# A change to a kernel

A Trainium2 kernel in raw Bass. Each change is traced through the code before it is run; then its result is given, and at the end why.

## The inputs

From the reference program:

~~~python
kernel_name = 'mk_sandwich_d1_jaxref_r8_98fb61'
~~~

The reference program's inputs, by name, type and shape:

~~~text
L0_attn_x: float32 [1, 2048, 128]
L0_attn_W_hg: float32 [256, 128]
L0_attn_W_out: float32 [128, 128]
L0_ffn_wqkv: float32 [2, 128, 1536]
L0_ffn_q_scale: float32 [2, 64]
L0_ffn_k_scale: float32 [2, 64]
L0_ffn_wo: float32 [2, 512, 128]
L0_ffn_ln_g: float32 [2, 128]
L0_ffn_ln_b: float32 [2, 128]
L0_ffn_w1: float32 [2, 128, 682]
L0_ffn_b1: float32 [2, 682]
L0_ffn_w2: float32 [2, 341, 128]
L0_ffn_b2: float32 [2, 128]
~~~

## The kernel

This version passes the check below. Parts that the changes do not touch are left out, as marked.

~~~python
from contextlib import ExitStack
import numpy as np
import concourse.bass as bass
from concourse import mybir
F32 = mybir.dt.float32
F32R = mybir.dt.float32r
BF16 = mybir.dt.bfloat16
I32 = mybir.dt.int32
ALU = mybir.AluOpType
ACT = mybir.ActivationFunctionType
AX = mybir.AxisListType
P = 128
DIM = 128
N = 2048
HEADS, DH, WINDOW = 8, 64, 64
INNER = HEADS * DH
PAIRS = HEADS // 2
HID = int(DIM * 4 * 2 / 3)
DEPTH = 2
TILES = N // P
GT = 4
GROUPS = TILES // GT
GTOK = GT * P
LAST = DEPTH * GROUPS
CHUNKS = [(0, 128), (128, 128), (256, HID - 256)]
TAIL = HID - 256
TABW = 4 * DH
MASKED = -1.0e30
LN_EPS = 1e-5
NORM_FLOOR = 1e-24
RSQRT_SEED = 0x5F3759DF
CHAIN = {0: 5, 1: 6}
# ... lines 33 to 39 left out
    scale = base[None, :] ** power[:, None]
# ... lines 41 to 52 left out
def sandwich_kernel(nc, x, w_hg_t, w_out_t, wqkv, wo, ln_g, ln_b, w1, b1, w2, b2,
                    tables, head_scales, consts, out):
    ctx = ExitStack()
    with ctx:
        def sb(name, shape, dt=F32):
            return ctx.enter_context(nc.sbuf_tensor(name, shape, dt))
        def sem(name):
            return ctx.enter_context(nc.semaphore(name))
        group_in = nc.dram_tensor("group_in", (LAST, 1 + GTOK, DIM), F32, kind="Internal").ap()
        def tiles_of(ap):
            return ap.rearrange("(k p) d -> p k d", p=P)
        def group_tiles(ap, g):
            return ap[:, GT * g:GT * g + GT, :] if isinstance(g, int) else ap[:, bass.ds(GT * g, GT), :]
# ... lines 66 to 68 left out
        ident = const[:, 0:P]
# ... lines 70 to 81 left out
        wo_sb = [sb(f"wo_sb{l}", [P, 4, DIM]) for l in range(DEPTH)]
        w2_sb = [sb(f"w2_sb{l}", [P, 3, DIM]) for l in range(DEPTH)]
        lngb = [sb(f"lngb{l}", [P, 2]) for l in range(DEPTH)]
        b1_sb = [sb(f"b1_sb{l}", [P, 6]) for l in range(DEPTH)]
        head_scale = sb("head_scale", [P, TABW])
        x_in = sb("x_in", [P, TILES, DIM])
        normed = sb("normed", [P, TILES, DIM])
# ... lines 89 to 97 left out
        x_res = sb("x_res", [P, GT, DIM])
# ... lines 99 to 118 left out
        probs_t = sb("probs_t", [P, HEADS, P])
        o_tok = sb("o_tok", [P, INNER])
        o_t = sb("o_t", [P, 4, P])
        x_attn = sb("x_attn", [P, GT + 1, DIM])
        x_early = sb("x_early", [P, 2, DIM])
        h2 = sb("h2", [P, GT, DIM])
        h2_t = sb("h2_t", [P, GTOK])
        h2_hi, h2_lo = sb("h2_hi", [P, GTOK], F32R), sb("h2_lo", [P, GTOK], F32R)
        gelu_g = sb("gelu_g", [P, 3, GTOK])
        gated = sb("gated", [P, 3, GTOK])
        y = sb("y", [P, GT, DIM])
        y_out = sb("y_out", [P, GT, DIM])
# ... lines 131 to 133 left out
        bank = [ctx.enter_context(nc.psum_tensor(f"bank{i}", [P, 512], F32)) for i in range(4)]
        upper = ctx.enter_context(nc.psum_tensor("upper", [P, 4, 512], F32))
# ... lines 136 to 140 left out
        misc_bank = bank[7]
        pt_bank = s_bank
        o_bank = bank[2]
        up_bank = [(bank[3], bank[4]), (bank[0], bank[1]), (bank[7], bank[2])]
        ht_bank, h2t_bank = bank[3], bank[4]
# ... lines 146 to 159 left out
        early_moved = sem("early_moved")
# ... lines 161 to 171 left out
        h2_var, h2_floored, h2_dev = sem("h2_var"), sem("h2_floored"), sem("h2_dev")
        y_var, y_floored, y_dev = sem("y_var"), sem("y_floored"), sem("y_dev")
        qt_done, kt_done, q_saved, k_saved, v_saved = sem("qt_done"), sem("kt_done"), sem("q_saved"), sem("k_saved"), sem("v_saved")
        s_done, max_ready, exp_done = sem("s_done"), sem("max_ready"), sem("exp_done")
        pt_done, pt_saved0, pt_saved1 = sem("pt_done"), sem("pt_saved0"), sem("pt_saved1")
        pv_done, o_ready, ot_done, ot_saved = sem("pv_done"), sem("o_ready"), sem("ot_done"), sem("ot_saved")
        wo_done, xa_ready = sem("wo_done"), sem("xa_ready")
        h2_in, carry_in, h2_ready = sem("h2_in"), sem("carry_in"), sem("h2_ready")
        h2t_done, h2t_saved, h2_split = sem("h2t_done"), sem("h2t_saved"), sem("h2_split")
        up_done, gelu_done, gated_done = sem("up_done"), sem("gelu_done"), sem("gated_done")
        down_done, y_read, y_ready = sem("down_done"), sem("y_read"), sem("y_ready")
        out_ready, stored = sem("out_ready"), sem("stored")
        FIRST_LAYER = 32 * GROUPS
        y_normed = sem("y_normed")
# ... lines 186 to 188 left out
        def need(eng, s, value):
            if isinstance(value, int) and value <= 0:
                return
            eng.wait_ge(s, value)
            if eng.engine == mybir.EngineType.SP and not isinstance(value, int):
                settle(eng)
# ... lines 195 to 204 left out
                    self.first = self.t % TILES == 0
                else:
                    self.valid, self.layer, self.first = True, layer, False
        def passes(eng, body, steps=None):
            body(-1, 0)
            body(0, 0)
            for layer in range(DEPTH):
                G0, G1 = GROUPS * layer + 1, GROUPS * (layer + 1) - 1
                if steps:
                    steps.enter()
                with eng.Fori(G0, G1) as G:
                    if steps:
                        steps.at(G - G0, CHAIN[layer])
                    body(G, layer)
                if steps:
                    steps.leave(G1 - G0)
                body(G1, layer)
                body(G1 + 1, layer)
        class Steps:
            def __init__(self, eng, s):
                self.eng, self.sem, self.base, self.n = eng, s, 0, 0
            def mark(self, ins):
# ... lines 227 to 243 left out
        PIECES = 5
        @block.sync
        def _(sp):
# ... lines 247 to 282 left out
            def load_residual(G, j):
                need(sp, xa_ready, GT * (G - 1) + j + 1)
                sp.dma_start(x_res[:, j, :], group_in[G, 1 + j * P:1 + (j + 1) * P, :]).then_inc(res_in[j], 16)
            def load_h2(F):
                need(sp, xa_ready, GT * F + GT)
                need(sp, early_moved, F + 1)
                sp.dma_start(h2[0:1, :, 64:128], x_attn[P - 1:P, 0:GT, 64:128]).then_inc(h2_in, 16)
                sp.dma_start(h2[:, :, 0:64], x_attn[:, 1:GT + 1, 0:64]).then_inc(h2_in, 16)
                sp.dma_start(h2[1:113, :, 64:128], x_attn[0:112, 1:GT + 1, 64:128]).then_inc(h2_in, 16)
                sp.dma_start(h2[113:128, :, 64:128], x_attn[112:127, 1:GT + 1, 64:128]).then_inc(h2_in, 16)
            def load_carry(F):
                need(sp, h2_in, 64 * (F + 1))
                ends = isinstance(F, int) and F % GROUPS == GROUPS - 1
                last = zeros[P - 1:P, 64:128] if ends else x_attn[P - 1:P, GT, 64:128]
                sp.dma_start(x_attn[P - 1:P, 0, 64:128], last).then_inc(carry_in, 16)
            def store(F, layer):
                if layer == 0:
                    need(sp, y_ready, F + 1)
                    sp.dma_start(tiles_of(group_in[F + GROUPS, 1:1 + GTOK, :]), y[:, :, :]).then_inc(stored, 16)
                    if not (isinstance(F, int) and F == GROUPS - 1):
                        sp.dma_start(group_in[F + GROUPS + 1, 0:1, :], y[P - 1:P, GT - 1, :]).then_inc(stored, 16)
                else:
                    need(sp, out_ready, F - GROUPS + 1)
                    sp.dma_start(by_group(out)[F - GROUPS], y_out[:, :, :]).then_inc(stored, 16)
                need(sp, carry_in, 16 * (F + 1))
            def store_mixed(g):
                sp.dma_start(tiles_of(group_in[g, 1:1 + GTOK, :]), group_tiles(normed, g)).then_inc(xf_stored, 16)
                if not (isinstance(g, int) and g == GROUPS - 1):
                    src = normed[P - 1:P, GT * g + GT - 1, :]
                    sp.dma_start(group_in[g + 1, 0:1, :], src).then_inc(xf_stored, 16)
# ... lines 313 to 322 left out
            sp.wait_ge(xf_ready, GROUPS)
            store_mixed(GROUPS - 1)
            sp.wait_ge(xf_stored, 16 * (2 * GROUPS - 1))
            def body(G, layer):
                number = isinstance(G, int)
                for j in range(GT):
                    cur = At(G, j, 0, layer)
                    if j == 0 and not (number and not 0 <= G < LAST - 1):
                        load_tables(G + 1)
                        if layer == 0 or (number and G <= GROUPS):
                            need(sp, stored, 16 + 32 * (G - 1))
                        else:
                            sp.wait_ge(stored, FIRST_LAYER)
                        load_group(G + 1)
                    ffn = j == 0 and not (number and G < 1)
                    if ffn:
                        load_h2(G - 1)
                    if cur.valid and not (number and cur.t < GT):
                        load_residual(cur.group, cur.slot)
                    if cur.valid:
                        need(sp, pv_done, cur.t - 3)
                        need(sp, v_saved, cur.t + 1)
                        sp.dma_start(v_mid[cur.slot][0:64, :], v_tok[(cur.slot - 1) % GT][64:128, :]).then_inc(v_mid_in[cur.slot], 16)
                        sp.dma_start(v_mid[cur.slot][64:128, :], v_tok[cur.slot][0:64, :]).then_inc(v_mid_in[cur.slot], 16)
                    if ffn:
                        load_carry(G - 1)
                        if number and G == LAST:
                            store(LAST - 2, DEPTH - 1)
                if not (number and (G < 1 or G == LAST - 1)):
                    store(G - 1, (G - 1) // GROUPS if number else layer)
            passes(sp, body)
            sp.wait_ge(stored, FIRST_LAYER + 16 * GROUPS)
        @block.gpsimd
        def _(pool):
# ... lines 357 to 389 left out
            def deviation_roots(n, variance_in, floored_in, done):
                pool.wait_ge(variance_in, n)
                pool.tensor_tensor(floored[:, 2 * HEADS:], mean_var[:, 0:GT, 1], eps[:, :], ALU.add).then_inc(floored_in, 1)
                pool.wait_ge(floored_in, n)
                pool.tensor_tensor(rn[:, 2 * HEADS:], floored[:, 2 * HEADS:], minus_half[:, 0:GT], ALU.pow).then_inc(done, 1)
            pool.wait_ge(init_done, 5)
            def body(G, layer):
                number = isinstance(G, int)
                for j in range(GT):
                    cur = At(G, j, 0, layer)
                    t = cur.t
                    if cur.valid:
                        pool.wait_ge(q_rot, 2 * (t + 1))
                        pool.wait_ge(k_rot, 2 * (t + 1))
                        need(pool, kt_done, t - 1)
                        pool.tensor_tensor(rot[cur.par][:, :, 0:32], rot_cos[:, :, 0:32], rot_sin[:, :, 32:64], ALU.add).then_inc(rot_added, 1)
                        pool.tensor_tensor(rot[cur.par][:, :, 32:64], rot_cos[:, :, 32:64], rot_sin[:, :, 0:32], ALU.add).then_inc(rot_added, 1)
                    if not (number and not 0 <= G < LAST - 1):
                        scale_table(G + 1, j)
                    if cur.valid:
                        norm_roots(t)
                    if j == 1 and not (number and G < 1):
                        deviation_roots(G, h2_var, h2_floored, h2_dev)
                    if j == 3 and (G > GROUPS if number else layer == DEPTH - 1):
                        deviation_roots(G - GROUPS, y_var, y_floored, y_dev)
                    if cur.valid:
                        pool.wait_ge(rn_ready, t + 1)
                        pool.wait_ge(rot_added, 2 * (t + 1))
                        pool.tensor_tensor(rot[cur.par][:, :, :], rot[cur.par][:, :, :],
                                           rn[:, 0:2 * HEADS].unsqueeze(2).broadcast_to([P, 2 * HEADS, DH]),
                                           ALU.mult).then_inc(rot_scaled, 1)
                    if not number and layer == 0 and j == 2:
                        low_half(G)
                    if cur.valid and cur.slot == 0 and not (number and G < 0):
                        pool.wait_ge(k_saved, t)
                        pool.wait_ge(s_done, 2 * (t - GT + 1))
                        settle(pool)
                        if cur.first:
                            pool.memset(k_t[:, :, 0:WINDOW], 0.0).then_inc(k_carried, 1)
                        else:
                            pool.tensor_copy(k_t[:, :, 0:WINDOW], k_t[:, :, GTOK:GTOK + WINDOW]).then_inc(k_carried, 1)
                    if j == 3 and (G > GROUPS if number else layer == DEPTH - 1):
                        g = G - 1 - GROUPS
                        pool.wait_ge(y_normed, g + 1)
                        pool.tensor_tensor(y_out[:, :, :], y_out[:, :, :], group_tiles(x_in, g), ALU.add).then_inc(out_ready, 1)
            passes(pool, body)
        W_IN = 16 * DEPTH * 12
        @block.tensor
        def _(pe):
            def product3(out_ap, lhs, rhs, lhs_lo, rhs_lo, rhs_lo_ready=None):
                pe.matmul(out_ap, lhs, rhs, start=True, stop=False)
                pe.matmul(out_ap, lhs_lo, rhs, start=False, stop=False)
# ... lines 442 to 488 left out
                        h = half * HEADS + 2 * p
                        last = pe.transpose(b[:, p * P:(p + 1) * P], rot[a.par][:, h:h + 2, :].rearrange("p h d -> p (h d)"), ident)
                    last.then_inc(ready, 1)
            def transpose_o(a):
                pe.wait_ge(o_ready, a.t + 1)
                need(pe, xa_ready, a.t)
                for c in range(4):
                    last = pe.transpose(misc_bank[:, c * P:(c + 1) * P], o_tok[:, c * P:(c + 1) * P], ident)
                last.then_inc(ot_done, 1)
            def project_qkv(a):
                pe.wait_ge(ht_hi, a.group + 1)
                pe.wait_ge(ht_lo, a.group + 1)
                need(pe, q_rot, 2 * a.t)
                need(pe, k_rot, 2 * a.t)
# ... lines 503 to 511 left out
            def transpose_probs(a, half):
                pe.wait_ge(exp_done, 2 * a.t + 1 + half)
                for h in range(4 * half, 4 * half + 4):
                    last = pe.transpose(pt_bank[half][:, (h % 4) * P:(h % 4 + 1) * P], probs[:, h, :], ident)
                last.then_inc(pt_done, 1)
            def project_out(a):
                pe.wait_ge(ot_saved, a.t + 1)
                for c in range(4):
                    last = pe.matmul(misc_bank[:, 0:DIM], o_t[:, c, :], wo_sb[a.layer][:, c, :],
                                     start=(c == 0), stop=(c == 3))
                last.then_inc(wo_done, 1)
            def scores(a):
                if a.slot == 0:
# ... lines 525 to 557 left out
            def transpose_h2(F):
                pe.wait_ge(h2_ready, F + 1)
                for k in range(GT):
                    last = pe.transpose(h2t_bank[:, k * P:(k + 1) * P], h2[:, k, :], ident)
                last.then_inc(h2t_done, 1)
            def feed_forward(F, layer, t_now):
                taken = min(t_now, DEPTH * TILES) if isinstance(F, int) else t_now
                pe.wait_ge(h2t_saved, 2 * F + 1)
                for c, (c0, cn) in enumerate(CHUNKS):
                    if c == 1:
                        pe.wait_ge(q_rot, 2 * taken)
                        pe.wait_ge(k_rot, 2 * taken)
                        pe.wait_ge(squared, 2 * taken)
                    if c == 2:
                        pe.wait_ge(ot_saved, min(t_now - 3, DEPTH * TILES) if isinstance(F, int) else t_now - 3)
                        pe.wait_ge(xa_ready, min(t_now - 4, DEPTH * TILES) if isinstance(F, int) else t_now - 4)
                        pe.wait_ge(o_ready, min(t_now - 2, DEPTH * TILES) if isinstance(F, int) else t_now - 2)
                    cols = [slice(part * HID + c0, part * HID + c0 + cn) for part in range(2)]
                    for part, (b, w) in enumerate(zip(up_bank[c], cols)):
                        if c == 0 and part == 1:
                            pe.wait_ge(h2t_saved, 2 * F + 2)
                            settle(pe)
                        pe.matmul(b[0:cn, :], w1_hi[layer][:, w], h2_hi[:, :], start=True, stop=False)
                        pe.matmul(b[0:cn, :], w1_lo[layer][:, w], h2_hi[:, :], start=False, stop=False)
                    if c == 0:
                        pe.wait_ge(h2_split, F + 1)
                        settle(pe)
                    for b, w in zip(up_bank[c], cols):
                        last = pe.matmul(b[0:cn, :], w1_hi[layer][:, w], h2_lo[:, :], start=False, stop=True)
                    last.then_inc(up_done, 1)
                for c, (c0, cn) in enumerate(CHUNKS):
                    pe.wait_ge(gated_done, 3 * F + c + 1)
                    for k in range(GT):
                        rows = cn + 1 if c == 2 else cn
                        last = pe.matmul(y_bank[:, k * P:(k + 1) * P], gated[0:rows, c, k * P:(k + 1) * P],
                                         w2_sb[layer][0:rows, c, :], start=(c == 0 and k == 0), stop=(c == 2),
                                         skip_group_check=True)
                last.then_inc(down_done, 1)
            pe.wait_ge(init_done, 5)
            pe.wait_ge(const_bf, 3)
            pe.wait_ge(w_ffn_in, W_IN)
            pe.wait_ge(low_split, PIECES)
            transpose_inputs(0)
            def body(G, layer):
                number = isinstance(G, int)
                if number and G == GROUPS - 1:
                    pe.wait_ge(w_high, 2 * DEPTH)
                    pe.wait_ge(w_split, 4)
                for j in range(GT):
                    cur, prev, mid, done, after = (At(G, j, back, layer) for back in range(5))
                    ffn = j == 2 and not (number and G < 1)
                    if cur.valid:
                        project_qkv(cur)
                    if after.valid:
                        project_out(after)
                    if mid.valid:
                        transpose_probs(mid, 0)
                        transpose_probs(mid, 1)
                    if prev.valid:
                        if j == 3:
                            pe.wait_ge(y_read, G + 1)
                        transpose_qk(prev)
                    if done.valid:
                        transpose_o(done)
                    if mid.valid:
                        mix_values(mid)
                    if prev.valid:
                        pe.wait_ge(q_saved, prev.t + 1)
                        pe.wait_ge(k_saved, prev.t + 1)
                    if j == 0 and not (number and not 0 <= G < LAST - 1):
                        transpose_inputs(G + 1)
                    if ffn:
                        transpose_h2(G - 1)
                    if prev.valid:
                        scores(prev)
                    if ffn:
                        feed_forward(G - 1, (G - 1) // GROUPS if number else layer, cur.t + 1 if not number
                                     else min(cur.t + 1, DEPTH * TILES + 4))
            passes(pe, body)
        @block.scalar
        def _(act):
            act.wait_ge(w_mix_in, 32)
# ... lines 640 to 684 left out
            def exponentials(a, half):
                act.wait_ge(max_ready, 2 * a.t + 1 + half)
                if half == 0:
                    need(act, pt_done, 2 * a.t)
                    need(act, o_ready, a.t - 1)
                for h in range(4 * half, 4 * half + 4):
                    last = act.activation(probs[:, h, :], s_bank[half][:, (h % 4) * P:(h % 4 + 1) * P], ACT.Exp,
                                          bias=neg_max[a.par][:, h:h + 1], accum_out=row_sum[a.par][:, h:h + 1])
                last.then_inc(exp_done, 1)
            def body(G, layer):
                number = isinstance(G, int)
                for j in range(GT):
                    cur, prev, mid, done = (At(G, j, back, layer) for back in range(4))
                    if mid.valid:
                        exponentials(mid, 0)
                        exponentials(mid, 1)
                    if cur.valid:
                        act.wait_ge(v_done, cur.t + 1)
                        need(act, pv_done, cur.t - 3)
                        if not (number and cur.t < GT):
                            moved = At(G, j, 3, layer)
                            act.wait_ge(v_mid_in[moved.slot], 32 * (moved.group + 1))
                        act.copy(v_tok[cur.slot][:, :], v_bank[:, :]).then_inc(v_saved, 1)
                        need(act, ss_ready, cur.t)
                        for n, (b, read) in enumerate(((q_bank, q_rot), (k_bank, k_rot))):
                            act.wait_ge(read, 2 * (cur.t + 1))
                            act.activation(sq[:, n * INNER:(n + 1) * INNER], b[:, :], ACT.Square).then_inc(squared, 1)
                    if mid.valid:
                        act.wait_ge(pt_done, 2 * mid.t + 1)
                        need(act, pv_done, mid.t)
                        act.copy(probs_t[:, 0:4, :], pt_bank[0][:, :].rearrange("p (h t) -> p h t", h=4)).then_inc(pt_saved0, 1)
                    if prev.valid:
                        act.wait_ge(qt_done, prev.t + 1)
                        need(act, s_done, 2 * prev.t)
                        act.copy(q_t[:, :, :], qt_bank[:, :].rearrange("p (c t) -> p c t", c=PAIRS)).then_inc(q_saved, 1)
                        act.wait_ge(kt_done, prev.t + 1)
                        if prev.slot == GT - 1:
                            act.wait_ge(k_carried, prev.group + 1)
                        act.copy(k_t[:, :, WINDOW + prev.slot * P:WINDOW + (prev.slot + 1) * P],
                                 kt_bank[:, :].rearrange("p (c t) -> p c t", c=PAIRS)).then_inc(k_saved, 1)
                    if done.valid:
                        act.wait_ge(ot_done, done.t + 1)
                        need(act, wo_done, done.t)
                        act.copy(o_t[:, :, :], misc_bank[:, :].rearrange("p (c t) -> p c t", c=4)).then_inc(ot_saved, 1)
                    if j == 0 and not (number and not 0 <= G < LAST - 1):
                        save_inputs(G + 1)
                    if j == 2 and not (number and G < 1):
                        F = G - 1
                        l = F // GROUPS if number else layer
                        act.wait_ge(h2t_done, F + 1)
                        for dst in (h2_hi, h2_t):
                            act.activation(dst[:, :], h2t_bank[:, :], ACT.Identity, bias=lngb[l][:, 1:2],
                                           scale=lngb[l][:, 0:1]).then_inc(h2t_saved, 1)
                        for c, (c0, cn) in enumerate(CHUNKS):
                            act.wait_ge(up_done, 3 * F + c + 1)
                            act.activation(gelu_g[0:cn, c, :], up_bank[c][1][0:cn, :], ACT.Gelu,
                                           bias=b1_sb[l][0:cn, 3 + c:4 + c]).then_inc(gelu_done, 1)
            passes(act, body)
        @block.vector
        def _(dve):
            steps = Steps(dve, dve_chain)
# ... lines 746 to 878 left out
            def variances(src, done):
                settle(dve)
                for k in range(GT):
                    last = dve.bn_stats(stats[:, k, :], src[:, k, :])
                link(last)
                settle(dve)
                for k in range(GT):
                    last = dve.bn_aggr(mean_var[:, k, :], stats[:, k, :])
                last.then_inc(done, 1)
            def normalise_tiles(dst, src, ready, n):
                dve.wait_ge(ready, n)
                for k in range(GT):
                    col = 2 * HEADS + k
                    last = dve.tensor_scalar(dst[:, k, :], src[:, k, :], mean_var[:, k, 0:1], rn[:, col:col + 1],
                                             ALU.subtract, ALU.mult)
                return last
            def save_probs(a):
                dve.wait_ge(pt_done, 2 * a.t + 2)
                need(dve, pv_done, a.t)
                dve.tensor_copy(probs_t[:, 4:8, :], pt_bank[1][:, :].rearrange("p (h t) -> p h t", h=4)).then_inc(pt_saved1, 1)
            def add_residual(a):
                dve.wait_ge(wo_done, a.t + 1)
                if isinstance(a.t, int) and a.t < GT:
                    dve.wait_ge(x_res_first, 16)
                else:
                    dve.wait_ge(res_in[a.slot], 16 * a.group)
                dst = x_early[:, a.slot, :] if a.slot < 2 else x_attn[:, a.slot + 1, :]
                dve.tensor_tensor(dst, misc_bank[:, 0:DIM], x_res[:, a.slot, :], ALU.add).then_inc(xa_ready, 1)
            def row_max(a, half):
                dve.wait_ge(s_done, 2 * a.t + 1 + half)
                need(dve, exp_done, 2 * (a.t - 1))
                src = s_bank[half][:, :].rearrange("p (h k) -> p h k", h=4)
                dve.tensor_reduce(neg_max[a.par][:, 4 * half:4 * half + 4], src, AX.X, ALU.max, negate=True).then_inc(max_ready, 1)
            def invert_sums(a):
                dve.wait_ge(exp_done, 2 * a.t + 2)
                steps.mark(dve.reciprocal(inv_sum[:, :], row_sum[a.par][:, :]))
            def divide_o(a):
                steps.catch_up()
                dve.wait_ge(pv_done, a.t + 1)
                need(dve, ot_done, a.t)
                split = lambda ap: ap.rearrange("p (c f d) -> p f c d", f=2, d=DH)
                inverse = inv_sum[:, :].rearrange("p (f c) -> p f c", f=2).unsqueeze(3).broadcast_to([P, 2, PAIRS, DH])
                dve.tensor_tensor(split(o_tok[:, :]), split(o_bank[:, :]), inverse, ALU.mult).then_inc(o_ready, 1)
            def split_h2(F):
                dve.wait_ge(h2t_saved, 2 * (F + 1))
                dve.tensor_tensor(h2_lo[:, :], h2_t[:, :], h2_hi[:, :].bitcast(F32), ALU.subtract).then_inc(h2_split, 1)
            def gate(F, layer, c, cn):
                dve.wait_ge(gelu_done, 3 * F + c + 1)
                dve.scalar_tensor_tensor(gated[0:cn, c, :], up_bank[c][0][0:cn, :], b1_sb[layer][0:cn, c:c + 1],
                                         gelu_g[0:cn, c, :], ALU.add, ALU.mult).then_inc(gated_done, 1)
            def place_early(G):
                if not (isinstance(G, int) and G >= LAST):
                    dve.wait_ge(xa_ready, GT * G + 2)
                    dve.tensor_copy(x_attn[:, 1:3, :], x_early[:, :, :]).then_inc(early_moved, 1)
            def finish_group(F, layer):
                dve.wait_ge(down_done, F + 1)
                dve.wait_ge(stored, 16 + 32 * F if layer == 0 else FIRST_LAYER)
                add = dve.tensor_tensor(y[:, :, :], y_bank[:, :].rearrange("p (k d) -> p k d", k=GT),
                                        x_attn[:, 1:GT + 1, :], ALU.add)
                add.then_inc(y_read, 1)
                dve.wait_ge(y_read, F + 2)
                dve.wait_ge(carry_in, 16 * (F + 1))
                place_early(F + 1)
                if layer == 0:
                    dve.nop().then_inc(y_ready, 1)
            def body(G, layer):
                number = isinstance(G, int)
                for j in range(GT):
                    cur, prev, mid, done, after = (At(G, j, back, layer) for back in range(5))
                    norm, ffn = (j == n and not (number and G < 1) for n in (1, 2))
                    final = j == 3 and (GROUPS < G != LAST - 1 if number else layer == DEPTH - 1)
                    if mid.valid and j != 3:
                        row_max(mid, 0)
                    if done.valid and j != 3:
                        invert_sums(done)
                    if done.valid and j != 3:
                        divide_o(done)
                    if mid.valid and j != 3:
                        row_max(mid, 1)
                    if cur.valid:
                        rotate(cur)
                    if after.valid:
                        add_residual(after)
                    if j == 0 and number and G == LAST:
                        variances(y, y_var)
                        dve.wait_ge(stored, FIRST_LAYER + 16 * (LAST - 2 - GROUPS))
                        normalise_tiles(y_out, y, y_dev, LAST - 1 - GROUPS).then_inc(y_normed, 1)
                    if mid.valid:
                        save_probs(mid)
                    if ffn:
                        normalise_tiles(h2, h2, h2_dev, G).then_inc(h2_ready, 1)
                    if cur.valid:
                        sum_squares(cur)
                    if norm:
                        dve.wait_ge(h2_in, 64 * G)
                        variances(h2, h2_var)
                    if final:
                        variances(y, y_var)
                        need(dve, stored, FIRST_LAYER + 16 * (G - 1 - GROUPS))
                        normalise_tiles(y_out, y, y_dev, G - GROUPS).then_inc(y_normed, 1)
                    if j == 0 and not (number and not 0 <= G < LAST - 1):
                        split_inputs(G + 1)
                    if ffn:
                        split_h2(G - 1)
                    if j == 2:
                        if mid.valid:
                            invert_sums(mid)
                            divide_o(mid)
                        for half in range(2):
                            if prev.valid:
                                row_max(prev, half)
                    if ffn:
                        l = (G - 1) // GROUPS if number else layer
                        for c, (c0, cn) in enumerate(CHUNKS):
                            gate(G - 1, l, c, cn)
                        finish_group(G - 1, l)
                    elif j == 2 and number and G == 0:
                        dve.nop().then_inc(y_read, 1)
                        place_early(0)
            passes(dve, body, steps)
def kernel(L0_attn_x, L0_attn_W_hg, L0_attn_W_out, L0_ffn_wqkv, L0_ffn_q_scale, L0_ffn_k_scale, L0_ffn_wo,
           L0_ffn_ln_g, L0_ffn_ln_b, L0_ffn_w1, L0_ffn_b1, L0_ffn_w2, L0_ffn_b2):
    import concourse.bacc as bacc
    from concourse.bass_utils import run_bass_kernel_spmd
    tables = np.tile(rotary_tables().reshape(GROUPS, GT, P, TABW).transpose(0, 2, 1, 3), (DEPTH, 1, 1, 1))
# ... lines 1004 to 1015 left out
    args = [nc.dram_tensor(k, a.shape, mybir.dt.from_np(a.dtype), kind="ExternalInput").ap() for k, a in arrays.items()]
    out = nc.dram_tensor("out", (N, DIM), F32, kind="ExternalOutput").ap()
# ... lines 1018 to 1021 left out
~~~

## The check

Each version is built for the chip and then run in the instruction-level simulator with its race detector on. The run must end, and the outputs must be finite and agree with the reference within bounds. A version can fail by a data race, a semaphore race, a deadlock, NaN or inf, wrong values, a read of memory that it has not written, or a refusal by the build. The simulator fills memory that was never written with NaN and refuses most reads of bytes that still belong to an earlier tile. The race detector takes semaphore waits and drains, with what follows from them, as order. Queue order serves between TensorE's matmuls and transposes, except in the row-tile case below; on another engine it does not order a compute instruction's write after an earlier compute instruction's read, whatever the distance. It also counts as data races, when nothing orders them, two engines on one PSUM bank and 32-partition quadrant, reads included; two matmuls from different row tiles of one tiling mode into one bank and quadrant; and two Pool instructions in which different Q7 cores both read or both write the same 16 partitions, the cores being counted from each operand's start partition. A wait on an engine's compute instruction covers its earlier compute instructions. Most reads of SBUF or PSUM bytes last written under another tensor's name are refused, padding included.

## Change 1, to the kernel above

~~~diff
--- before.py
+++ after.py
@@ -120,6 +120,7 @@
         o_tok = sb("o_tok", [P, INNER])
         o_t = sb("o_t", [P, 4, P])
         x_attn = sb("x_attn", [P, GT + 1, DIM])
+        x_last = normed
         x_early = sb("x_early", [P, 2, DIM])
         h2 = sb("h2", [P, GT, DIM])
         h2_t = sb("h2_t", [P, GTOK])
@@ -205,7 +206,9 @@
                     self.first = self.t % TILES == 0
                 else:
                     self.valid, self.layer, self.first = True, layer, False
-        def passes(eng, body, steps=None):
+        def tile(t):
+            return At(t // GT, t % GT, 3, DEPTH - 1)
+        def passes(eng, body, ending, steps=None):
             body(-1, 0)
             body(0, 0)
             for layer in range(DEPTH):
@@ -218,8 +221,11 @@
                     body(G, layer)
                 if steps:
                     steps.leave(G1 - G0)
-                body(G1, layer)
-                body(G1 + 1, layer)
+                if layer < DEPTH - 1:
+                    body(G1, layer)
+                    body(G1 + 1, layer)
+            body(LAST - 1, DEPTH - 1, 2)
+            ending()
         class Steps:
             def __init__(self, eng, s):
                 self.eng, self.sem, self.base, self.n = eng, s, 0, 0
@@ -285,16 +291,22 @@
                 sp.dma_start(x_res[:, j, :], group_in[G, 1 + j * P:1 + (j + 1) * P, :]).then_inc(res_in[j], 16)
             def load_h2(F):
                 need(sp, xa_ready, GT * F + GT)
-                need(sp, early_moved, F + 1)
-                sp.dma_start(h2[0:1, :, 64:128], x_attn[P - 1:P, 0:GT, 64:128]).then_inc(h2_in, 16)
-                sp.dma_start(h2[:, :, 0:64], x_attn[:, 1:GT + 1, 0:64]).then_inc(h2_in, 16)
-                sp.dma_start(h2[1:113, :, 64:128], x_attn[0:112, 1:GT + 1, 64:128]).then_inc(h2_in, 16)
-                sp.dma_start(h2[113:128, :, 64:128], x_attn[112:127, 1:GT + 1, 64:128]).then_inc(h2_in, 16)
+                src = x_attn
+                if isinstance(F, int) and F == LAST - 1:
+                    need(sp, h2t_done, F)
+                    src = x_last
+                else:
+                    need(sp, early_moved, F + 1)
+                sp.dma_start(h2[0:1, :, 64:128], src[P - 1:P, 0:GT, 64:128]).then_inc(h2_in, 16)
+                sp.dma_start(h2[:, :, 0:64], src[:, 1:GT + 1, 0:64]).then_inc(h2_in, 16)
+                sp.dma_start(h2[1:113, :, 64:128], src[0:112, 1:GT + 1, 64:128]).then_inc(h2_in, 16)
+                sp.dma_start(h2[113:128, :, 64:128], src[112:127, 1:GT + 1, 64:128]).then_inc(h2_in, 16)
             def load_carry(F):
                 need(sp, h2_in, 64 * (F + 1))
                 ends = isinstance(F, int) and F % GROUPS == GROUPS - 1
                 last = zeros[P - 1:P, 64:128] if ends else x_attn[P - 1:P, GT, 64:128]
-                sp.dma_start(x_attn[P - 1:P, 0, 64:128], last).then_inc(carry_in, 16)
+                dst = x_last if isinstance(F, int) and F == LAST - 2 else x_attn
+                sp.dma_start(dst[P - 1:P, 0, 64:128], last).then_inc(carry_in, 16)
             def store(F, layer):
                 if layer == 0:
                     need(sp, y_ready, F + 1)
@@ -304,7 +316,8 @@
                 else:
                     need(sp, out_ready, F - GROUPS + 1)
                     sp.dma_start(by_group(out)[F - GROUPS], y_out[:, :, :]).then_inc(stored, 16)
-                need(sp, carry_in, 16 * (F + 1))
+                if not (isinstance(F, int) and F == LAST - 1):
+                    need(sp, carry_in, 16 * (F + 1))
             def store_mixed(g):
                 sp.dma_start(tiles_of(group_in[g, 1:1 + GTOK, :]), group_tiles(normed, g)).then_inc(xf_stored, 16)
                 if not (isinstance(g, int) and g == GROUPS - 1):
@@ -323,9 +336,9 @@
             sp.wait_ge(xf_ready, GROUPS)
             store_mixed(GROUPS - 1)
             sp.wait_ge(xf_stored, 16 * (2 * GROUPS - 1))
-            def body(G, layer):
+            def body(G, layer, count=GT):
                 number = isinstance(G, int)
-                for j in range(GT):
+                for j in range(count):
                     cur = At(G, j, 0, layer)
                     if j == 0 and not (number and not 0 <= G < LAST - 1):
                         load_tables(G + 1)
@@ -346,11 +359,13 @@
                         sp.dma_start(v_mid[cur.slot][64:128, :], v_tok[cur.slot][0:64, :]).then_inc(v_mid_in[cur.slot], 16)
                     if ffn:
                         load_carry(G - 1)
-                        if number and G == LAST:
-                            store(LAST - 2, DEPTH - 1)
-                if not (number and (G < 1 or G == LAST - 1)):
+                if count == GT and not (number and G < 1):
                     store(G - 1, (G - 1) // GROUPS if number else layer)
-            passes(sp, body)
+            def ending():
+                load_h2(LAST - 1)
+                store(LAST - 2, DEPTH - 1)
+                store(LAST - 1, DEPTH - 1)
+            passes(sp, body, ending)
             sp.wait_ge(stored, FIRST_LAYER + 16 * GROUPS)
         @block.gpsimd
         def _(pool):
@@ -392,10 +407,13 @@
                 pool.tensor_tensor(floored[:, 2 * HEADS:], mean_var[:, 0:GT, 1], eps[:, :], ALU.add).then_inc(floored_in, 1)
                 pool.wait_ge(floored_in, n)
                 pool.tensor_tensor(rn[:, 2 * HEADS:], floored[:, 2 * HEADS:], minus_half[:, 0:GT], ALU.pow).then_inc(done, 1)
+            def add_input(g):
+                pool.wait_ge(y_normed, g + 1)
+                pool.tensor_tensor(y_out[:, :, :], y_out[:, :, :], group_tiles(x_in, g), ALU.add).then_inc(out_ready, 1)
             pool.wait_ge(init_done, 5)
-            def body(G, layer):
+            def body(G, layer, count=GT):
                 number = isinstance(G, int)
-                for j in range(GT):
+                for j in range(count):
                     cur = At(G, j, 0, layer)
                     t = cur.t
                     if cur.valid:
@@ -429,10 +447,13 @@
                         else:
                             pool.tensor_copy(k_t[:, :, 0:WINDOW], k_t[:, :, GTOK:GTOK + WINDOW]).then_inc(k_carried, 1)
                     if j == 3 and (G > GROUPS if number else layer == DEPTH - 1):
-                        g = G - 1 - GROUPS
-                        pool.wait_ge(y_normed, g + 1)
-                        pool.tensor_tensor(y_out[:, :, :], y_out[:, :, :], group_tiles(x_in, g), ALU.add).then_inc(out_ready, 1)
-            passes(pool, body)
+                        add_input(G - 1 - GROUPS)
+            def ending():
+                deviation_roots(LAST, h2_var, h2_floored, h2_dev)
+                for g in (GROUPS - 2, GROUPS - 1):
+                    deviation_roots(g + 1, y_var, y_floored, y_dev)
+                    add_input(g)
+            passes(pool, body, ending)
         W_IN = 16 * DEPTH * 12
         @block.tensor
         def _(pe):
@@ -489,11 +510,13 @@
                         h = half * HEADS + 2 * p
                         last = pe.transpose(b[:, p * P:(p + 1) * P], rot[a.par][:, h:h + 2, :].rearrange("p h d -> p (h d)"), ident)
                     last.then_inc(ready, 1)
-            def transpose_o(a):
+            def transpose_o(a, to=None):
                 pe.wait_ge(o_ready, a.t + 1)
-                need(pe, xa_ready, a.t)
+                if to is None:
+                    need(pe, xa_ready, a.t)
+                    to = misc_bank
                 for c in range(4):
-                    last = pe.transpose(misc_bank[:, c * P:(c + 1) * P], o_tok[:, c * P:(c + 1) * P], ident)
+                    last = pe.transpose(to[:, c * P:(c + 1) * P], o_tok[:, c * P:(c + 1) * P], ident)
                 last.then_inc(ot_done, 1)
             def project_qkv(a):
                 pe.wait_ge(ht_hi, a.group + 1)
@@ -514,10 +537,10 @@
                 for h in range(4 * half, 4 * half + 4):
                     last = pe.transpose(pt_bank[half][:, (h % 4) * P:(h % 4 + 1) * P], probs[:, h, :], ident)
                 last.then_inc(pt_done, 1)
-            def project_out(a):
+            def project_out(a, to=misc_bank):
                 pe.wait_ge(ot_saved, a.t + 1)
                 for c in range(4):
-                    last = pe.matmul(misc_bank[:, 0:DIM], o_t[:, c, :], wo_sb[a.layer][:, c, :],
+                    last = pe.matmul(to[:, 0:DIM], o_t[:, c, :], wo_sb[a.layer][:, c, :],
                                      start=(c == 0), stop=(c == 3))
                 last.then_inc(wo_done, 1)
             def scores(a):
@@ -560,7 +583,7 @@
                 for k in range(GT):
                     last = pe.transpose(h2t_bank[:, k * P:(k + 1) * P], h2[:, k, :], ident)
                 last.then_inc(h2t_done, 1)
-            def feed_forward(F, layer, t_now):
+            def feed_forward(F, layer, t_now, between=None):
                 taken = min(t_now, DEPTH * TILES) if isinstance(F, int) else t_now
                 pe.wait_ge(h2t_saved, 2 * F + 1)
                 for c, (c0, cn) in enumerate(CHUNKS):
@@ -575,6 +598,8 @@
                     cols = [slice(part * HID + c0, part * HID + c0 + cn) for part in range(2)]
                     for part, (b, w) in enumerate(zip(up_bank[c], cols)):
                         if c == 0 and part == 1:
+                            if between:
+                                between()
                             pe.wait_ge(h2t_saved, 2 * F + 2)
                             settle(pe)
                         pe.matmul(b[0:cn, :], w1_hi[layer][:, w], h2_hi[:, :], start=True, stop=False)
@@ -598,12 +623,12 @@
             pe.wait_ge(w_ffn_in, W_IN)
             pe.wait_ge(low_split, PIECES)
             transpose_inputs(0)
-            def body(G, layer):
+            def body(G, layer, count=GT):
                 number = isinstance(G, int)
                 if number and G == GROUPS - 1:
                     pe.wait_ge(w_high, 2 * DEPTH)
                     pe.wait_ge(w_split, 4)
-                for j in range(GT):
+                for j in range(count):
                     cur, prev, mid, done, after = (At(G, j, back, layer) for back in range(5))
                     ffn = j == 2 and not (number and G < 1)
                     if cur.valid:
@@ -633,7 +658,21 @@
                     if ffn:
                         feed_forward(G - 1, (G - 1) // GROUPS if number else layer, cur.t + 1 if not number
                                      else min(cur.t + 1, DEPTH * TILES + 4))
-            passes(pe, body)
+            def ending():
+                third, last = tile(DEPTH * TILES - 2), tile(DEPTH * TILES - 1)
+                project_out(tile(DEPTH * TILES - 3))
+                transpose_probs(last, 0)
+                transpose_probs(last, 1)
+                transpose_o(third)
+                mix_values(last)
+                transpose_h2(LAST - 2)
+                project_out(third)
+                transpose_o(last, pt_bank[0])
+                feed_forward(LAST - 2, DEPTH - 1, DEPTH * TILES + 3, lambda: project_out(last, pt_bank[1]))
+                pe.wait_ge(y_read, LAST)
+                transpose_h2(LAST - 1)
+                feed_forward(LAST - 1, DEPTH - 1, DEPTH * TILES + 4)
+            passes(pe, body, ending)
         @block.scalar
         def _(act):
             act.wait_ge(w_mix_in, 32)
@@ -691,9 +730,26 @@
                     last = act.activation(probs[:, h, :], s_bank[half][:, (h % 4) * P:(h % 4 + 1) * P], ACT.Exp,
                                           bias=neg_max[a.par][:, h:h + 1], accum_out=row_sum[a.par][:, h:h + 1])
                 last.then_inc(exp_done, 1)
-            def body(G, layer):
+            def save_probs(a):
+                act.wait_ge(pt_done, 2 * a.t + 1)
+                need(act, pv_done, a.t)
+                act.copy(probs_t[:, 0:4, :], pt_bank[0][:, :].rearrange("p (h t) -> p h t", h=4)).then_inc(pt_saved0, 1)
+            def save_o(a, src=misc_bank):
+                act.wait_ge(ot_done, a.t + 1)
+                need(act, wo_done, a.t)
+                act.copy(o_t[:, :, :], src[:, :].rearrange("p (c t) -> p c t", c=4)).then_inc(ot_saved, 1)
+            def save_h2(F, l, dst):
+                act.wait_ge(h2t_done, F + 1)
+                act.activation(dst[:, :], h2t_bank[:, :], ACT.Identity, bias=lngb[l][:, 1:2],
+                               scale=lngb[l][:, 0:1]).then_inc(h2t_saved, 1)
+            def gelus(F, l):
+                for c, (c0, cn) in enumerate(CHUNKS):
+                    act.wait_ge(up_done, 3 * F + c + 1)
+                    act.activation(gelu_g[0:cn, c, :], up_bank[c][1][0:cn, :], ACT.Gelu,
+                                   bias=b1_sb[l][0:cn, 3 + c:4 + c]).then_inc(gelu_done, 1)
+            def body(G, layer, count=GT):
                 number = isinstance(G, int)
-                for j in range(GT):
+                for j in range(count):
                     cur, prev, mid, done = (At(G, j, back, layer) for back in range(4))
                     if mid.valid:
                         exponentials(mid, 0)
@@ -710,9 +766,7 @@
                             act.wait_ge(read, 2 * (cur.t + 1))
                             act.activation(sq[:, n * INNER:(n + 1) * INNER], b[:, :], ACT.Square).then_inc(squared, 1)
                     if mid.valid:
-                        act.wait_ge(pt_done, 2 * mid.t + 1)
-                        need(act, pv_done, mid.t)
-                        act.copy(probs_t[:, 0:4, :], pt_bank[0][:, :].rearrange("p (h t) -> p h t", h=4)).then_inc(pt_saved0, 1)
+                        save_probs(mid)
                     if prev.valid:
                         act.wait_ge(qt_done, prev.t + 1)
                         need(act, s_done, 2 * prev.t)
@@ -723,23 +777,29 @@
                         act.copy(k_t[:, :, WINDOW + prev.slot * P:WINDOW + (prev.slot + 1) * P],
                                  kt_bank[:, :].rearrange("p (c t) -> p c t", c=PAIRS)).then_inc(k_saved, 1)
                     if done.valid:
-                        act.wait_ge(ot_done, done.t + 1)
-                        need(act, wo_done, done.t)
-                        act.copy(o_t[:, :, :], misc_bank[:, :].rearrange("p (c t) -> p c t", c=4)).then_inc(ot_saved, 1)
+                        save_o(done)
                     if j == 0 and not (number and not 0 <= G < LAST - 1):
                         save_inputs(G + 1)
                     if j == 2 and not (number and G < 1):
                         F = G - 1
                         l = F // GROUPS if number else layer
-                        act.wait_ge(h2t_done, F + 1)
                         for dst in (h2_hi, h2_t):
-                            act.activation(dst[:, :], h2t_bank[:, :], ACT.Identity, bias=lngb[l][:, 1:2],
-                                           scale=lngb[l][:, 0:1]).then_inc(h2t_saved, 1)
-                        for c, (c0, cn) in enumerate(CHUNKS):
-                            act.wait_ge(up_done, 3 * F + c + 1)
-                            act.activation(gelu_g[0:cn, c, :], up_bank[c][1][0:cn, :], ACT.Gelu,
-                                           bias=b1_sb[l][0:cn, 3 + c:4 + c]).then_inc(gelu_done, 1)
-            passes(act, body)
+                            save_h2(F, l, dst)
+                        gelus(F, l)
+            def ending():
+                third, last = tile(DEPTH * TILES - 2), tile(DEPTH * TILES - 1)
+                exponentials(last, 0)
+                exponentials(last, 1)
+                save_probs(last)
+                save_o(third)
+                save_h2(LAST - 2, DEPTH - 1, h2_hi)
+                save_o(last, pt_bank[0])
+                save_h2(LAST - 2, DEPTH - 1, h2_t)
+                gelus(LAST - 2, DEPTH - 1)
+                for dst in (h2_hi, h2_t):
+                    save_h2(LAST - 1, DEPTH - 1, dst)
+                gelus(LAST - 1, DEPTH - 1)
+            passes(act, body, ending)
         @block.vector
         def _(dve):
             steps = Steps(dve, dve_chain)
@@ -896,14 +956,16 @@
                 dve.wait_ge(pt_done, 2 * a.t + 2)
                 need(dve, pv_done, a.t)
                 dve.tensor_copy(probs_t[:, 4:8, :], pt_bank[1][:, :].rearrange("p (h t) -> p h t", h=4)).then_inc(pt_saved1, 1)
-            def add_residual(a):
+            def add_residual(a, src=misc_bank):
                 dve.wait_ge(wo_done, a.t + 1)
                 if isinstance(a.t, int) and a.t < GT:
                     dve.wait_ge(x_res_first, 16)
                 else:
                     dve.wait_ge(res_in[a.slot], 16 * a.group)
                 dst = x_early[:, a.slot, :] if a.slot < 2 else x_attn[:, a.slot + 1, :]
-                dve.tensor_tensor(dst, misc_bank[:, 0:DIM], x_res[:, a.slot, :], ALU.add).then_inc(xa_ready, 1)
+                if isinstance(a.t, int) and a.group == LAST - 1:
+                    dst = x_last[:, a.slot + 1, :]
+                dve.tensor_tensor(dst, src[:, 0:DIM], x_res[:, a.slot, :], ALU.add).then_inc(xa_ready, 1)
             def row_max(a, half):
                 dve.wait_ge(s_done, 2 * a.t + 1 + half)
                 need(dve, exp_done, 2 * (a.t - 1))
@@ -927,26 +989,28 @@
                 dve.scalar_tensor_tensor(gated[0:cn, c, :], up_bank[c][0][0:cn, :], b1_sb[layer][0:cn, c:c + 1],
                                          gelu_g[0:cn, c, :], ALU.add, ALU.mult).then_inc(gated_done, 1)
             def place_early(G):
-                if not (isinstance(G, int) and G >= LAST):
+                if not (isinstance(G, int) and G >= LAST - 1):
                     dve.wait_ge(xa_ready, GT * G + 2)
                     dve.tensor_copy(x_attn[:, 1:3, :], x_early[:, :, :]).then_inc(early_moved, 1)
-            def finish_group(F, layer):
+            def sum_group(F, layer, attended):
                 dve.wait_ge(down_done, F + 1)
                 dve.wait_ge(stored, 16 + 32 * F if layer == 0 else FIRST_LAYER)
                 add = dve.tensor_tensor(y[:, :, :], y_bank[:, :].rearrange("p (k d) -> p k d", k=GT),
-                                        x_attn[:, 1:GT + 1, :], ALU.add)
+                                        attended[:, 1:GT + 1, :], ALU.add)
                 add.then_inc(y_read, 1)
                 dve.wait_ge(y_read, F + 2)
+            def finish_group(F, layer):
+                sum_group(F, layer, x_attn)
                 dve.wait_ge(carry_in, 16 * (F + 1))
                 place_early(F + 1)
                 if layer == 0:
                     dve.nop().then_inc(y_ready, 1)
-            def body(G, layer):
+            def body(G, layer, count=GT):
                 number = isinstance(G, int)
-                for j in range(GT):
+                for j in range(count):
                     cur, prev, mid, done, after = (At(G, j, back, layer) for back in range(5))
                     norm, ffn = (j == n and not (number and G < 1) for n in (1, 2))
-                    final = j == 3 and (GROUPS < G != LAST - 1 if number else layer == DEPTH - 1)
+                    final = j == 3 and (G > GROUPS if number else layer == DEPTH - 1)
                     if mid.valid and j != 3:
                         row_max(mid, 0)
                     if done.valid and j != 3:
@@ -959,10 +1023,6 @@
                         rotate(cur)
                     if after.valid:
                         add_residual(after)
-                    if j == 0 and number and G == LAST:
-                        variances(y, y_var)
-                        dve.wait_ge(stored, FIRST_LAYER + 16 * (LAST - 2 - GROUPS))
-                        normalise_tiles(y_out, y, y_dev, LAST - 1 - GROUPS).then_inc(y_normed, 1)
                     if mid.valid:
                         save_probs(mid)
                     if ffn:
@@ -995,7 +1055,39 @@
                     elif j == 2 and number and G == 0:
                         dve.nop().then_inc(y_read, 1)
                         place_early(0)
-            passes(dve, body, steps)
+            def gates(F, layer):
+                for c, (c0, cn) in enumerate(CHUNKS):
+                    gate(F, layer, c, cn)
+            def normalise_out(g):
+                need(dve, stored, FIRST_LAYER + 16 * g)
+                normalise_tiles(y_out, y, y_dev, g + 1).then_inc(y_normed, 1)
+            def ending():
+                third, last = tile(DEPTH * TILES - 2), tile(DEPTH * TILES - 1)
+                row_max(last, 0)
+                invert_sums(third)
+                divide_o(third)
+                row_max(last, 1)
+                add_residual(tile(DEPTH * TILES - 3))
+                save_probs(last)
+                invert_sums(last)
+                normalise_tiles(h2, h2, h2_dev, LAST - 1).then_inc(h2_ready, 1)
+                divide_o(last)
+                add_residual(third)
+                split_h2(LAST - 2)
+                add_residual(last, pt_bank[1])
+                gates(LAST - 2, DEPTH - 1)
+                dve.wait_ge(h2_in, 64 * LAST)
+                variances(h2, h2_var)
+                sum_group(LAST - 2, DEPTH - 1, x_attn)
+                normalise_tiles(h2, h2, h2_dev, LAST).then_inc(h2_ready, 1)
+                variances(y, y_var)
+                split_h2(LAST - 1)
+                normalise_out(GROUPS - 2)
+                gates(LAST - 1, DEPTH - 1)
+                sum_group(LAST - 1, DEPTH - 1, x_last)
+                variances(y, y_var)
+                normalise_out(GROUPS - 1)
+            passes(dve, body, ending, steps)
 def kernel(L0_attn_x, L0_attn_W_hg, L0_attn_W_out, L0_ffn_wqkv, L0_ffn_q_scale, L0_ffn_k_scale, L0_ffn_wo,
            L0_ffn_ln_g, L0_ffn_ln_b, L0_ffn_w1, L0_ffn_b1, L0_ffn_w2, L0_ffn_b2):
     import concourse.bacc as bacc
~~~

### Trace

1. Hunks in order.
- `x_last = normed`: an alias, `[P, 16, DIM]`.
- `tile`, and `passes` with `ending`: layer 1 ends with `body(7, 1, 2)`, then `ending()`.
- `load_h2`: for F=7 the source is `x_last`, and the wait is `h2t_done` instead of `early_moved`.
- `load_carry`: for F=6 the destination is `x_last`.
- `store`: the `carry_in` wait is dropped for F=7.
- Sync body and ending: `load_h2(7)`, `store(6)`, `store(7)`.
- Pool: `add_input` and an ending (mean_var, floored, rn, y_out).
- PE: `transpose_o`/`project_out` take `to`, `feed_forward` takes `between`, and there is an ending using misc_bank and pt_bank[0]/[1].
- ACT: helpers and an ending (probs_t, o_t, h2_hi, h2_t, gelu_g).
- DVE: `add_residual` to `x_last` for group 7, `place_early` cut at 7, `sum_group`, and an ending (y, y_out, h2).

2. Constants: TILES=16, GROUPS=4, LAST=8, 32 tiles. `At.__init__` is partly left out. The waits fit t = 4G+j+3-back: `variances(h2)` at j=1 of G needs tile 4G-1, which `after` (back 4) reaches at j=0. `tile(t)` with back 3 then gives exactly t. So `body(7,1,2)` has cur 31, prev 30 and 31, mid 29 and 30, done 28 and 29, after 27 and 28. The ending must do mid 31, done 30 and 31, after 29, 30 and 31. All five endings list those tiles, so no tile is lost.

3. Can PE, ACT and DVE block each other in the ending? PE `project_out(29)` waits for `ot_saved` 30, given by ACT `save_o(29)` in body(7), j=1. DVE `divide_o(30)` gives `o_ready` 31; `transpose_o(30)` needs `xa_ready` 30, given by `add_residual(29)`. `transpose_o(31, pt_bank[0])` needs `o_ready` 32, which DVE issues before `add_residual(30)`. ACT saves h2_hi (`h2t_saved` 13), then o_t (`ot_saved` 32), then h2_t (14). PE takes 13, runs the first c=0 part, then `between` waits for 32, then 14. DVE `split_h2(6)` wants 14 after `add_residual(30)`, whose `wo_done` 31 comes before `transpose_o(31)`. No cycle is found here.

4. Are the pt banks free for reuse? ACT `save_probs(31)` reads pt_bank[0] and precedes `save_h2(6, h2_hi)`. `transpose_o(31)` waits for `o_ready` 32; that follows `pv_done` 32, and `mix_values` (left out) must have consumed both probs_t halves, whose saves read those banks. For pt_bank[1], DVE `save_probs(31)` itself precedes `divide_o(31)`, so `o_ready` 32 covers it. For pt_bank[0] this argument rests on the hidden wait of `mix_values` for `pt_saved0`, without which probs_t would already be read unordered. `add_residual(31)` reads pt_bank[1] after `wo_done` 32.

5. Feed-forward waits for F=6: t_now=35, so `ot_saved` min(32,32)=32, `xa_ready` min(31,32)=31, `o_ready` 32. misc_bank's last readers are `save_o(30)` and `add_residual(30)`, covered by 32 and 31. For F=7: 32, 32, 32. `y_read` starts at 1 from the nop and is 8 after F=6; PE waits for `LAST`=8 before `transpose_h2(7)`. These agree.

6. y and y_out on DVE: `sum_group(7)` overwrites y, which `normalise_out(2)` read. `down_done` 8 follows `gated_done` 24, issued by DVE after that read, so it covers it. `normalise_out(3)` needs `stored` 128+48, given by `store(6)` after `out_ready` 3. In Pool, `deviation_roots(3)` and `add_input(2)` precede the last pair. mean_var is rewritten after `h2_dev` 8, and after the `link(last)` in `variances`. That part is ordered.

7. `x_last` bytes: is normed still in use? `store_mixed` reads are DMAs, and sync waits for `xf_stored` 16*7 before its body. DVE writes tile 28 only after `res_in[0]` from a later sync DMA, so those reads are covered. Slots 1 to 4 receive tiles 28 to 31, and `load_h2(7)` waits for `xa_ready` 32.

8. Slot 0 of `x_last`, partition 127, columns 64:128, has another writer: `sp.dma_start(dst[P - 1:P, 0, 64:128], last).then_inc(carry_in, 16)` with F=6, issued in body(7), j=0, after `h2_in` 448. It raises `carry_in` to 112. Its reader is the first DMA of `load_h2(7)`: `src[P - 1:P, 0:GT, 64:128]`, whose index 0 is exactly those 64 floats. Is `carry_in` 112 waited for in between?

9. Sync after the carry: j=1 has cur 32, invalid, so nothing is issued. `count == GT` is false, so `store` and its `need(sp, carry_in, ...)` are skipped. `ending()` starts with `load_h2(LAST - 1)`, whose waits are `xa_ready` 32 and `h2t_done` 7. `store(LAST - 2, ...)`, with `need(sp, carry_in, 112)`, comes only afterwards.

10. Could another engine carry the order? Formerly DVE `finish_group(6)` waited for `carry_in` 112, then `place_early(7)` raised `early_moved` to 8, which `load_h2(7)` awaited. Now `place_early` stops at G>=7, `load_h2(7)` has no `early_moved` wait, and `sum_group(6)` contains no carry wait. `xa_ready` 32 comes from residual adds on `wo_done` and `res_in`; `h2t_done` 7 comes from PE after `h2_ready` 7, built from h2 DMAs finished before the carry was issued. The last printed carry waits before this point are for 96 (DVE F=5, sync `store(5)`). Printed code holds no other path.

11. Does the shared SP queue order the two DMAs? The Trainium skill's DMA page, under "Two DMAs through the same engine are not ordered", says a later DMA may read stale bytes that an earlier one writes, even on one queue, and that the full completion semaphore is the available order. `settle` in `need` applies only to non-integer values, and these are integers. The carry write and the h2 read stay unordered.

12. Is the carry's own source safe? It reads `x_attn[127, 4, 64:128]`. Group 7 adds go to `x_last` and `place_early(7)` is gone, so nothing overwrites it. `h2` before `load_h2(7)` is covered by `h2t_done` 7: PE's transposes of group 6 follow DVE's normalise.

13. Weighing: the counts, banks and y buffers traced hold, subject to the hidden helpers. The fault is the read-after-write between the `carry_in` DMA of F=6 and the first h2 DMA of F=7 on normed slot 0. In time the carry would probably land long before, so values may well be right, but the missing order is present on every schedule, and the detector is expected to report a data race.

Verdict before the run: it fails with a data race (chance of passing: 5 in 100).

### Result

The version failed with a data race.

~~~text
RaceCondition: Single-core race (core 0)
READ(normed) without proper synchronization with prior op WRITE(normed) that updates carry_in to 112, but this READ only waited on carry_in >= 96. Both are SDMA packets (numbered per (queue, engine) ring, over the whole run, in the order their producers registered them): prior is packets on HWDGE queue of SP (qSPDynamicHW) engines 0,1,2,3,4,5,6,7,8,9,10,11,12,13,14,15 (#215 on engine 0); current is packets on HWDGE queue of SP (qSPDynamicHW) engines 0,1,2,3 (#216 on engine 0): the two DMAs spray these bytes over their engines differently (or the simulator does not know which engine moves which [cut]
Prior Instruction I-569 :  SP DMACopy wait:S[h2_in]>=448 out=[dt.float32@normed_set+260160:[[2048, 1], [4, 16], [1, 4]]] in=[dt.float32@x_attn_set+81856:[[640, 1], [4, 16], [1, 4]]] queue=qSPDynamicHW mode=Copy oob_is_err=True cce_op=AluOpType.bypass single_packet=False ant_dge_precooked=False  update:S[carry_in]+=16
Current Instruction I-572 :  SP DMACopy wait:S[h2t_done]>=7 out=[dt.float32@h2_set+64:[[512, 1], [128, 4], [1, 64]]] in=[dt.float32@normed_set+260160:[[2048, 1], [128, 4], [1, 64]]] queue=qSPDynamicHW mode=Copy oob_is_err=True cce_op=AluOpType.bypass single_packet=False ant_dge_precooked=False  update:S[h2_in]+=16
~~~

## Trying a fix

Steps 8 to 11 found this fault: I-569 is the `load_carry(6)` write raising `carry_in` to 112; I-572 is `load_h2(7)`'s first DMA, covered only to 96. The message is cut after its spray remark. The repair makes SP wait for 112 before that read.

~~~diff
--- before.py
+++ after.py
@@ -295,4 +295,5 @@
                 if isinstance(F, int) and F == LAST - 1:
                     need(sp, h2t_done, F)
+                    need(sp, carry_in, 16 * F)
                     src = x_last
                 else:
~~~

For F=7 the new wait is for 112, exactly the full count after `load_carry(6)`, so the 64 floats have landed before I-572 reads them. SP issued that carry earlier, and its only wait, `h2_in` 448, is already met, so no deadlock follows. No later carry increment exists. The remaining risk is a fault later in the endings, in bank reuse or left-out helpers such as `mix_values`; the printed orders there hold, so passing is likely. Chance of passing: 86 in 100.

The patched version passed the check.

The run confirms that SP's wait for 112 removes the reported race and that nothing else fails this check; the patched version was not run on a chip. The wait cures the fault. It also holds the other three DMAs of `load_h2(7)`, which do not read those 64 floats, so they can no longer overlap the carry; placing the `src[P - 1:P, ...]` DMA last, behind the wait, would leave that overlap possible, but no run shown tests that form.

## Why change 1 failed

The deciding rule, on the Trainium skill's DMA page and borne out by the message, is that one queue does not order a DMA's read after an earlier DMA's write; the full completion count does. Before the change, `finish_group(6)` awaited the carry ahead of `place_early(7)`, whose `early_moved` gated `load_h2(7)`. By that page a chip could read stale bytes too, making `h2[0, 0, 64:128]` wrong.

The trace in hindsight. The trace's forecast was right, and steps 8 to 11 decided it. One sentence of step 2 is false, without effect on the verdict: not all five endings list those tiles. Only the PE, ACT and DVE endings handle tiles 29 to 31, each its own part, while the sync and Pool endings list none of them.

Step 4 rested on the unseen waits of `mix_values`, and step 2 inferred the tile numbering because `At.__init__` is partly left out. The patched version, which differs only by the added wait, settles for this check the doubts about the reused `pt_bank` halves and the left-out helpers. The trace named no second fault, and the run showed none.

To carry over. When a change redirects a buffer or drops a step such as `place_early`, list which waits that step passed on, and check that every read of bytes that a DMA wrote is still ordered after that DMA, as here by its full completion count, awaited directly or through another engine's wait.
